# A change to a kernel

A Trainium2 kernel in raw Bass. Each change is traced through the code before it is run; then its result is given, and at the end why.

## The inputs

From the reference program:

~~~python
kernel_name = 'mk_gnn_resnorm_d4_gnn_r8_2075d3'
~~~

The reference program's inputs, by name, type and shape:

~~~text
x: float32 [12500, 32]
src: int32 [212500]
dst: int32 [212500]
edge_attr_32: float32 [212500, 32]
edge_weight: float32 [212500]
L0_gnn_weight: float32 [32, 32]
L1_gnn_W1: float32 [64, 32]
L1_gnn_b1: float32 [32]
L1_gnn_gamma1: float32 [32]
L1_gnn_beta1: float32 [32]
L1_gnn_W2: float32 [32, 32]
L1_gnn_b2: float32 [32]
L1_gnn_gamma2: float32 [32]
L1_gnn_beta2: float32 [32]
L2_gnn_W1: float32 [32, 64]
L2_gnn_b1: float32 [64]
L2_gnn_W2: float32 [64, 32]
L2_gnn_b2: float32 [32]
L3_gnn_lin0_w: float32 [32, 32]
L3_gnn_lin0_b: float32 [32]
L3_gnn_en1_w: float32 [128, 32]
L3_gnn_en1_b: float32 [128]
L3_gnn_en2_w: float32 [1024, 128]
L3_gnn_en2_b: float32 [1024]
L3_gnn_conv_bias: float32 [32]
L3_gnn_gru_wih: float32 [96, 32]
L3_gnn_gru_whh: float32 [96, 32]
L3_gnn_gru_bih: float32 [96]
L3_gnn_gru_bhh: float32 [96]
~~~

## The kernel

This version passes the check below. Parts that the changes do not touch are left out, as marked.

~~~python
from contextlib import ExitStack
import numpy as np
import concourse.bass as bass
from concourse import mybir
ALU = mybir.AluOpType
ACT = mybir.ActivationFunctionType
AX = mybir.AxisListType.X
F32 = mybir.dt.float32
BF16 = mybir.dt.bfloat16
I32 = mybir.dt.int32
P = 128
N = 12500
D = 32
E = 212500
NB = 100
LO = N // NB
CHUNK = 4096
CC = CHUNK // P
NCH = -(-E // CHUNK)
EP = NCH * CHUNK
COLS = EP // P
G = 16
NG = -(-((E + NB * (P - 1)) // P) // G)
NG += NG % 2
TILES = NG * G
SPARE = (EP - E + P - 1) // P
TT = TILES + SPARE
SLOTS = 8
SUB = 32
D0 = -(-NB // SLOTS)
SET = 6
SETS = 4
QB = SET * SETS
NBLK = -(-((E + LO * D0 * (SUB - 1)) // SUB) // (4 * QB))
NQ = NBLK * QB
NSUB = NQ * 4
SB = QB * 4
FILL_D = 48
TD = -(-(NQ + SPARE) // FILL_D) * FILL_D
PW = SLOTS * D
MW = 1 + SUB
SR = 4
DR = 2 + D
# ... lines 44 to 47 left out
W = NB * D
Q = NB // 4
GD = G * D
def build(nc, a, out):
# ... lines 52 to 58 left out
        def sb(self, name, shape, dt=F32):
            return self.enter_context(nc.sbuf_tensor(f"{self.tag}_{name}", shape, dt))
        def ps(self, name, shape, dt=F32):
            return self.enter_context(nc.psum_tensor(f"{self.tag}_{name}", shape, dt))
        def sem(self, name):
            s = self.enter_context(nc.semaphore(f"{self.tag}_{name}"))
            self.sems.append(s)
            return s
        def end(self):
            with nc.Block() as block:
                @block.gpsimd
                def _(pool):
                    for s in self.sems:
                        pool.dma_reset(range(s.num, s.num + 1))
                        pool.sem_clear(s)
# ... lines 74 to 79 left out
    by_dst = dram("by_dst", [P, TD, DR])
# ... lines 81 to 83 left out
    sub_key = dram("sub_key", [NSUB])
    sub_seg = dram("sub_seg", [SB, NBLK, 2 * SB])
# ... lines 86 to 92 left out
    with top:
        def sb(name, shape, dt=F32):
            return top.enter_context(nc.sbuf_tensor(name, shape, dt))
# ... lines 96 to 101 left out
        before = sb("before", [P, P])
# ... lines 103 to 111 left out
        upto = sb("upto", [P, P])
        strip = sb("strip", [P, 4])
        strip_less = sb("strip_less", [P, 4])
        last_one = sb("last_one", [P, 1])
        base = sb("base", [P, D0])
        last_row = sb("last_row", [LO, D0], I32)
        with Phase('const') as ph:
            ramp = ph.sb("ramp", [P, P])
            from_strip = ph.sb("from_strip", [P, 5])
            filled, made, done = ph.sem("filled"), ph.sem("made"), ph.sem("done")
# ... lines 122 to 173 left out
        with Phase('keys') as ph:
# ... lines 175 to 238 left out
            hits, counted, cleared = ph.sem("hits"), ph.sem("counted"), ph.sem("cleared")
# ... lines 240 to 269 left out
            begun = ph.sb("begun", [P, TILES])
# ... lines 271 to 273 left out
            rowed, summed = ph.sem("rowed"), ph.sem("summed")
# ... lines 275 to 279 left out
                def _(pool):
                    pool.iota(tile_no[:, :], [[1, TILES]], base=0, channel_multiplier=0,
                              allow_small_or_imprecise_dtypes=True).then_inc(ramp_s, 1)
# ... lines 283 to 322 left out
        def order(other, bucket_d, lo_d, recs, R, start):
            FILL = max(f for f in range(1, 64) if TT % f == 0)
            FILLS = TT // FILL
            K = NB + 1
            EARLY, PIECE = 8, 512
            with Phase('order_' + other) as ph:
# ... lines 329 to 332 left out
                pos = ph.sb("pos", [P, CC], I32)
                row = ph.sb("row", [P, CC], I32)
                idx = [ph.sb(f"idx{s}", [P, CC], I32) for s in range(2)]
                rec = [ph.sb(f"rec{s}", [P, CC, R]) for s in range(2)]
                far = [ph.sb(f"far{s}", [P, CC], I32) for s in range(2)]
# ... lines 338 to 343 stand in the diff
                d_lo = [ph.sb(f"d_lo{s}", [P, CC], BF16) for s in range(2)]
# ... lines 345 to 352 left out
                keys_in = [ph.sem(f"keys_in{s}") for s in range(2)]
                rec_in = [ph.sem(f"rec_in{s}") for s in range(2)]
                sent = [ph.sem(f"sent{s}") for s in range(2)]
                keys_free, placed, begun, ranked, indexed, packed, free, blank, filled = (
                    ph.sem(n) for n in ("keys_free", "placed", "begun", "ranked", "indexed", "packed", "free",
                                        "blank", "filled"))
                def chunk(ap, c):
                    return ap[bass.ds(c * CHUNK, CHUNK)]
                with nc.Block() as block:
                    @block.sync
                    def _(sp):
# ... lines 364 to 366 left out
                        with sp.Fori(0, NCH // 2) as i:
                            for s in range(2):
# ... lines 369 to 381 left out
                                if R == SR:
                                    of = chunk(a["edge_weight"], c).rearrange("(p t) -> p t", t=CC)
                                    sp.dma_start(wgt[s][:, :], of).then_inc(rec_in[s], 16)
                                else:
                                    of = a["edge_attr_32"][bass.ds(c * CHUNK, CHUNK), :].rearrange("(p t) f -> p t f", t=CC)
                                    sp.dma_start(rec[s][:, :, 2:R], of).then_inc(rec_in[s], 16)
                        sp.wait_ge(filled, 16 * FILLS)
                    @block.vector
                    def _(dve):
                        dve.memset(empty[:, :, :], 0.0)
                        dve.memset(p_zero[:, :], 0.0)
                        dve.memset(nought[:, :], 0.0)
                        dve.tensor_copy(p_iota[:, 0:P], iota_b16[:, :])
# ... lines 395 to 400 stand in the diff
                        with dve.Fori(0, NCH // 2) as i:
                            for s in range(2):
                                c = i * 2 + s
                                dve.wait_ge(keys_in[s], i * 16 + 16)
                                dve.tensor_scalar(hit[0:K, :], bk[s][0:K, :], iota_p[0:K, :], None,
                                                  ALU.is_equal).then_inc(keys_free, 1)
# ... lines 407 to 438 left out
                    def _(pe):
# ... lines 440 to 442 left out
                        with pe.Fori(0, NCH) as c:
# ... lines 444 to 451 left out
                                                start=False, stop=True, skip_group_check=True)
# ... lines 453 to 465 stand in the diff
                        def send(i, s, first=False):
                            pool.wait_ge(indexed, i * 2 + (s + 1))
                            pool.wait_ge(packed, i * 2 + (s + 1))
                            pool.wait_ge(filled, 16 * FILLS)
                            pool.sem_inc(begun, 1)
                            for t in range(CC):
                                pool.indirect_dma_start(rows, bass.IndirectOffsetOnAxis(ap=idx[s][:, t:t + 1], axis=0),
                                                        rec[s][:, t, :], None).then_inc(sent[s], 16)
                                if t == EARLY - 1 and not first:
                                    pool.wait_ge(sent[1 - s], (i + s) * (16 * CC))
                                    pool.sem_inc(free, 1)
                        pool.sem_inc(free, 2)
# ... lines 478 to 485 left out
        with Phase('groups') as ph:
# ... lines 487 to 496 left out
            with nc.Block() as block:
                @block.tensor
                def _(pe):
                    pe.wait_ge(run_ok, 1)
                    pe.matmul(p_ahead[0:LO, 0:1], strict[0:LO, 0:LO], run[:, D0 - 1:D0],
                              start=True, stop=True).then_inc(ahead_ok, 1)
                @block.vector
                def _(dve):
# ... lines 505 to 528 left out
                    dve.tensor_scalar(base[0:LO, :], subs[:, :], float(SUB), None, ALU.mult)
                    dve.tensor_tensor(gap[:, :], gap[:, :], none[:, :], ALU.mult)
                    dve.drain()
                    dve.scalar_tensor_tensor(out=last_row[:, :], in0=run[:, :], scalar=-1.0, in1=gap[:, :],
                                             op0=ALU.add, op1=ALU.add)
# ... lines 534 to 540 stand in the diff
                lrow = [ph.sb(f"lrow{s}", [P, CHUNK], BF16) for s in range(2)]
                lot = [ph.sb(f"lot{s}", [P, CC]) for s in range(2)]
                buc = [ph.sb(f"buc{s}", [P, CC], BF16) for s in range(2)]
                far = [ph.sb(f"far{s}", [P, CC], I32) for s in range(2)]
# ... lines 545 to 551 left out
                now = [ph.sb(f"now{s}", [P, D0]) for s in range(2)]
                chosen = ph.sb("chosen", [P, CC, D0])
                at = ph.sb("at", [P, CC])
                pos = ph.sb("pos", [P, CC], I32)
# ... lines 556 to 562 stand in the diff
                p_at = [ph.ps(f"p_at{s}", [P, 512]) for s in range(2)]
# ... lines 564 to 572 stand in the diff
                    return chunk(ap, c).rearrange("(p t) -> p t", t=CC)
                with nc.Block() as block:
                    @block.sync
                    def _(sp):
                        def keys(c, s):
                            sp.wait_ge(keys_free, c + 1)
                            sp.sem_inc(begun, 1)
                            sp.dma_start(lrow[s][:, :],
                                         chunk(dst_lo16, c)[None, :].broadcast_to([P, CHUNK])).then_inc(keys_in[s], 16)
                            sp.dma_start(lot[s][:, :], by_tile(dst_lo, c)).then_inc(keys_in[s], 16)
                            sp.dma_start(buc[s][:, :], by_tile(dst_bucket, c)).then_inc(keys_in[s], 16)
                        def records(c, s):
                            sp.wait_ge(free, c + 1)
                            sp.sem_inc(begun, 1)
                            of = a["edge_attr_32"][bass.ds(c * CHUNK, CHUNK), :].rearrange("(p t) f -> p t f", t=CC)
# ... lines 588 to 596 stand in the diff
                            keys(i * 2 + 2, 0)
                            records(i * 2 + 1, 1)
# ... lines 599 to 605 stand in the diff
                            c = i * 2 + s
                            dve.wait_ge(keys_in[s], i * 48 + 48)
                            dve.wait_ge(looked, c + 1)
                            dve.tensor_scalar(lo_hit[s][0:K, :], lrow[s][0:K, :], iota_p[0:K, :], None, ALU.is_equal)
                            dve.tensor_tensor(lo_one[s][:, :, :], p_iota[:, None, 0:K].broadcast_to([P, CC, K]),
                                              lot[s][:, :, None].broadcast_to([P, CC, K]), ALU.is_equal)
# ... lines 612 to 635 left out
                        def select(i, s):
                            c = i * 2 + s
                            dve.wait_ge(looked, c + 3)
                            dve.tensor_tensor(chosen[:, :, :], p_at[s][:, 0:CC * D0].rearrange("p (t d) -> p t d", d=D0),
                                              d_one[s][:, :, :], ALU.mult)
                            dve.drain().then_inc(selected, 1)
# ... lines 642 to 645 left out
                            dve.tensor_scalar(row[:, :], pos[:, :], P - 1, None, ALU.bitwise_and)
                            dve.tensor_scalar(pos[:, :], pos[:, :], 7, None, ALU.arith_shift_right)
                            dve.drain()
# ... lines 649 to 661 stand in the diff
                        prepare(0, 1)
                        match(0, 1)
                        select(0, 0)
                        with dve.Fori(1, NCH // 2) as i:
# ... lines 666 to 707 left out
                    def _(act):
                        def chunk_of(i, s):
                            c = i * 2 + s
                            for m in range(PAIRS):
                                act.wait_ge(counted, c * PAIRS + (m + 1))
                                act.copy(now[m % 2][0:K, :], p_now[0:K, 0:D0]).then_inc(copied, 1)
                            act.wait_ge(prepared, c + 1)
                            act.wait_ge(rec_in[s], i * 32 + 32)
                            act.copy(rec[s][:, :, 0].bitcast(I32), far[s][:, :])
                            act.copy(rec[s][:, :, 1], key[s][:, :]).then_inc(packed, 1)
                        act.sem_inc(packed, 2)
                        with act.Fori(0, NCH // 2) as i:
# ... lines 720 to 722 left out
                    def _(pool):
                        rows = by_dst.rearrange("p t r -> (p t) r")
# ... lines 725 to 731 stand in the diff
                                                        rec[s][:, t, :], None).then_inc(sent[s], 16)
                                if t == EARLY - 1 and not first:
                                    pool.wait_ge(sent[1 - s], (i + s) * (16 * CC))
                                    pool.sem_inc(free, 1)
                        pool.sem_inc(free, 2)
# ... lines 737 to 741 left out
                        pool.wait_ge(sent[1], NCH // 2 * 16 * CC)
# ... lines 743 to 756 left out
        def across(name, of, rows=P):
# ... lines 758 to 791 left out
        for t, of in ((wih, a["wih_t"]), (whh, a["whh_t"])):
# ... lines 793 to 849 left out
                    def _(act):
                        act.wait_ge(centred, 1)
                        act.activation(sq[:, :], y[:, :], ACT.Square).then_inc(squared, 1)
                        act.wait_ge(varied, 1)
                        act.activation(v[:, :], v[:, :], ACT.Sqrt, bias=eps_t[0:LO, :],
                                       scale=1.0 / D).then_inc(rooted, 1)
# ... lines 856 to 882 left out
                    def _(act):
                        for q in range(Q):
                            act.wait_ge(t_ok, q + 1)
                            if q >= 2:
                                act.wait_ge(o_ok, q - 1)
                            act.copy(turned[q % 2][:, :], p_t[q % 2][:, 0:LO]).then_inc(c_ok, 1)
                    @block.vector
                    def _(dve):
                        for q in range(Q):
                            dve.wait_ge(o_ok, q + 1)
                            take(dve, q, [p[0:LO, 0:P] for p in p_o[q % 2]]).then_inc(taken, 1)
                ph.end()
        def store_table(tag, parts):
            with Phase(tag) as ph:
                stored = ph.sem("stored")
                with nc.Block() as block:
                    @block.sync
                    def _(sp):
                        for to, of in parts:
                            sp.dma_start(to, of).then_inc(stored, 16)
                        sp.wait_ge(stored, 16 * len(parts))
# ... lines 904 to 907 left out
                def _(dve):
                    dve.memset(t[:, :], 0.0)
# ... lines 910 to 921 left out
        class EdgeNetwork:
# ... lines 923 to 961 left out
            def end(self, sp):
                for s in range(2):
                    sp.wait_ge(self.kept[s], NI * 48 + 48)
# ... lines 965 to 1001 left out
            def copy(self, act, i, s):
                g = i * 2 + s
                act.wait_ge(self.turned, g + 1)
                act.wait_ge(self.mapped, g * 2 + 1)
                act.copy(self.attr_t[s][:, :], self.p_t[:, 0:QG // 4 * P]).then_inc(self.copied, 1)
# ... lines 1007 to 1025 left out
        def gather_sum(tag, meta, mr, tab, off, acc):
            with Phase(tag) as ph:
# ... lines 1028 to 1035 left out
                hits, summed, added, begun = (ph.sem(n) for n in ("hits", "summed", "added", "begun"))
                with nc.Block() as block:
# ... lines 1038 to 1065 left out
                    def _(act):
                        net.start_act(act)
                        with act.Fori(0, NI) as i:
                            for s in range(2):
                                net.split(act, i, s)
                                net.mark(act, i, s)
                                net.copy(act, i, s)
                                net.relu(act, i, s)
# ... lines 1074 to 1117 left out
                    def _(pe):
                        def group(i, s, edges):
# ... lines 1120 to 1127 left out
                            ins.then_inc(summed, 1)
                            if edges:
                                net.times(pe, i, s)
                        pe.sem_inc(summed, 2)
# ... lines 1132 to 1135 left out
                        with pe.Fori(NI, NJ) as i:
                            group(i, 0, False)
# ... lines 1138 to 1191 stand in the diff
                self.pairs = ph.sb("pairs", [width, QB * SUB])
                self.rows = ph.sb("rows", [SB, PW])
                self.total = ph.sb("total", [SB, PW])
                self.seg = ph.sb("seg", [SB, 2 * SB])
                self.seg_in, self.folded, self.rowed, self.joined, self.totalled, self.stored, self.agg_in, self.seg_begun = (
                    ph.sem(n) for n in ("seg_in", "folded", "rowed", "joined", "totalled", "stored", "agg_in", "seg_begun"))
# ... lines 1198 to 1216 left out
            def join(self, pe, n):
                pe.wait_ge(self.rowed, n + 1)
                pe.wait_ge(self.seg_in, n * 16)
                pe.wait_ge(self.totalled, n)
                pe.matmul(self.p_join[0:SB, :], self.seg[:, 0:SB], self.rows[:, :], start=True, stop=False)
                pe.matmul(self.p_join[0:SB, :], self.seg[:, SB:2 * SB], self.total[:, :],
                          start=False, stop=True).then_inc(self.joined, 1)
# ... lines 1224 to 1240 left out
        class PairSums(GroupSums):
# ... lines 1242 to 1255 left out
            def fetch(self, sp, b):
                sp.wait_ge(self.joined, b + 1)
                sp.sem_inc(self.seg_begun, 1)
                of = sub_seg[:, bass.ds(b, 1), :].rearrange("n b m -> n (b m)")
# ... lines 1260 to 1267 left out
            def join(self, pe, n):
                pe.wait_ge(self.turns, n)
                pe.wait_ge(self.seg_in, n * 80)
                pe.wait_ge(self.totalled, n)
                to = self.p_join[0:SB, :].rearrange("n (s o) -> n s o", o=D)
                for j in range(SB // D):
                    pe.matmul(to, self.seg4[:, j, :], self.turned[:, :, j, :], start=j == 0, stop=False)
                pe.matmul(self.p_join[0:SB, :], self.carry[:, :], self.total[:, :],
                          start=False, stop=True).then_inc(self.joined, 1)
        def dst_sum(tag, tab):
            with Phase(tag) as ph:
# ... lines 1279 to 1285 left out
                paired, taken, begun = (ph.sem(n) for n in ("paired", "taken", "begun"))
# ... lines 1287 to 1357 left out
                    def _(dve):
                        sums.start_dve(dve)
                        with dve.Fori(1, NBLK + 1) as b:
                            sums.take_rows(dve, dve.tensor_copy, b)
                            sums.take_total(dve, dve.tensor_copy, b)
# ... lines 1363 to 1378 left out
        def tally(dve, v, sq, squared, n):
# ... lines 1380 to 1385 stand in the diff
            hit = [ph.sb(f"hit{s}", [P, G, LO]) for s in range(2)]
# ... lines 1387 to 1392 left out
            rows_in = [ph.sem(f"rows_in{s}") for s in range(2)]
# ... lines 1394 to 1399 stand in the diff
                    def fetch(g, s):
                        sp.dma_start(mt[s][:, :, :], by_src[:, bass.ds(g * G, G), :]).then_inc(meta_in[s], 16)
                    sp.sem_inc(kept, 2)
                    with sp.Fori(0, NG // 2) as i:
                        for s in range(2):
# ... lines 1405 to 1410 stand in the diff
                        for s in range(2):
                            pool.wait_ge(meta_in[s], i * 16 + 16)
                            pool.wait_ge(tallied, i * 2 + (s + 1))
                            pool.sem_inc(begun, 1)
                            for j in range(G):
                                pool.indirect_dma_start(
                                    xg[s][:, j * D:(j + 1) * D], None, table[:, :],
                                    bass.IndirectOffsetOnAxis(ap=mt[s][:, j, 0:1].bitcast(I32), axis=0)).then_inc(rows_in[s], 16)
                @block.scalar
                def _(act):
                    def store(i, s):
                        act.dma_start(edge_h1[:, bass.ds((i * 2 + s) * GD, GD)], h[s][:, :]).then_inc(stored[s], 16)
# ... lines 1423 to 1461 left out
                def _(dve):
# ... lines 1463 to 1468 left out
                    def join(i, s, again=True):
# ... lines 1470 to 1486 left out
                    with dve.Fori(1, NG // 2 - 1) as i:
                        find(i, 1)
                        join(i, 0)
                        find(i + 1, 0)
                        join(i, 1)
# ... lines 1492 to 1497 stand in the diff
        def norm_terms(dve, s, q, g, be, b, mean, var, root, rooted, scale, shift, varied):
            dve.tensor_scalar(mean, s, 1.0 / E, None, ALU.mult)
            dve.tensor_scalar(var, q, 1.0 / E, None, ALU.mult)
            dve.drain()
            dve.tensor_tensor(shift, mean, mean, ALU.mult)
# ... lines 1503 to 1516 left out
        with Phase("l1s") as ph:
# ... lines 1518 to 1521 left out
            summed, cols_ok, folded, varied, rooted = (ph.sem(n) for n in ("summed", "cols_ok", "folded", "varied", "rooted"))
            with nc.Block() as block:
                @block.tensor
                def _(pe):
                    for k, t in enumerate((sums, squares)):
                        for c in range(4):
                            ins = pe.matmul(p_c[:, k:k + 1], t[:, c * P:(c + 1) * P], ones[:, 0:1],
                                            start=c == 0, stop=c == 3)
                    ins.then_inc(summed, 1)
                    pe.wait_ge(cols_ok, 1)
                    pe.matmul(p_f[:, 0:2], same_f[:, :], cols[:, :], start=True, stop=True).then_inc(folded, 1)
                @block.scalar
                def _(act):
                    act.wait_ge(varied, 1)
                    act.activation(root[:, :], var[:, :], ACT.Sqrt, bias=eps_t[:, :]).then_inc(rooted, 1)
                @block.vector
                def _(dve):
                    dve.wait_ge(summed, 1)
                    dve.tensor_copy(cols[:, :], p_c[:, 0:2]).then_inc(cols_ok, 1)
                    dve.wait_ge(folded, 1)
                    dve.tensor_copy(both[:, :], p_f[:, 0:2])
                    dve.drain()
                    norm_terms(dve, both[:, 0:1], both[:, 1:2], g1c[:, :], be1c[:, :], b1c[:, :], mean[:, :], var[:, :],
                               root[:, :], rooted, scale1[:, :], shift1[:, :], varied)
            ph.end()
        with Phase("l1b") as ph:
# ... lines 1548 to 1554 left out
            p_h = [ph.ps(f"p_h{s}", [P, 512]) for s in range(2)]
            in_ = [ph.sem(f"in_{s}") for s in range(2)]
# ... lines 1557 to 1562 stand in the diff
                    with sp.Fori(0, NG // 2) as i:
                        for s in range(2):
                            g = i * 2 + s
                            sp.wait_ge(turned, g + 1)
                            sp.wait_ge(masked, g + 1)
# ... lines 1568 to 1573 stand in the diff
                        pe.wait_ge(in_[s], i * 32 + 32)
                        pe.wait_ge(relued, i * 2 + (s + 1))
# ... lines 1576 to 1597 left out
                def _(act):
# ... lines 1599 to 1603 left out
                    def square(i, s):
                        g = i * 2 + s
                        act.wait_ge(ready, g + 1)
# ... lines 1607 to 1612 stand in the diff
                        relu(i, 1)
# ... lines 1614 to 1616 left out
                    relu(NG // 2 - 1, 1)
                    square(NG // 2 - 1, 0)
# ... lines 1619 to 1635 stand in the diff
                    dve.memset(sums[:, :], 0.0)
                    dve.memset(squares[:, :], 0.0)
# ... lines 1638 to 1648 stand in the diff
        with Phase("l1u") as ph:
# ... lines 1650 to 1652 left out
            summed, varied, rooted = (ph.sem(n) for n in ("summed", "varied", "rooted"))
            with nc.Block() as block:
                @block.tensor
                def _(pe):
                    for k, t in enumerate((sums, squares)):
                        ins = pe.matmul(p_a[k][:, :], ones[:, :], t[:, :], start=True, stop=True)
                    ins.then_inc(summed, 1)
                @block.scalar
                def _(act):
                    act.wait_ge(varied, 1)
                    act.activation(root[:, :], var[:, :], ACT.Sqrt, bias=eps_t[:, :]).then_inc(rooted, 1)
                @block.vector
                def _(dve):
                    dve.wait_ge(summed, 1)
                    for k in range(2):
                        dve.tensor_reduce(tot[k][:, :], p_a[k][:, :].rearrange("p (t f) -> p f t", f=D), AX, ALU.add)
                    dve.drain()
                    norm_terms(dve, tot[0][:, :], tot[1][:, :], g2r[:, :], be2r[:, :], b2r[:, :], mean[:, :], var[:, :],
                               root[:, :], rooted, scale2[:, :], shift2[:, :], varied)
            ph.end()
        with Phase("l1c") as ph:
# ... lines 1674 to 1679 left out
            hits, moved, relued, summed, added, begun = (ph.sem(n) for n in ("hits", "moved", "relued", "summed", "added", "begun"))
            with nc.Block() as block:
                @block.sync
                def _(sp):
# ... lines 1684 to 1690 stand in the diff
                @block.scalar
                def _(act):
                    with act.Fori(0, NG // 2) as i:
                        for s in range(2):
                            act.wait_ge(moved, i * 2 + (s + 1))
                            act.activation(u[s][:, :], u[s][:, :], ACT.Relu).then_inc(relued, 1)
                @block.vector
                def _(dve):
                    def group(i, s, again=True):
# ... lines 1700 to 1708 left out
                        for j in range(G):
                            if j == 4:
                                dve.drain()
                                dve.tensor_tensor(v, v, shift2[:, None, :].broadcast_to(wide), ALU.add).then_inc(moved, 1)
                            ins = dve.tensor_scalar(hit[s][:, j, :], iota_lo[:, :], mt[s][:, j, 1:2], None, ALU.is_equal)
                            if j == G - 1:
                                ins.then_inc(hits, 1)
                            if again:
                                add(g, s, j)
                    def add(g, s, j):
                        at = dve.snap(add_regs[j], min_val=0, max_val=W - D)
                        to = ACC[0:LO, bass.ds(at, D)]
                        if j == 0:
                            dve.wait_ge(summed, g + 3)
# ... lines 1723 to 1728 stand in the diff
                        group(i, 0)
                        group(i, 1)
                    add_sums(dve, added, summed, p_sum, off_s, ACC, NG - 2, 0)
                    add_sums(dve, added, summed, p_sum, off_s, ACC, NG - 1, 1)
                @block.tensor
                def _(pe):
# ... lines 1735 to 1741 stand in the diff
                                ins = pe.matmul(p_sum[s][0:LO, j * D:(j + 1) * D], hit[s][:, j, :],
                                                u[s][:, j * D:(j + 1) * D], start=True, stop=True)
                            ins.then_inc(summed, 1)
            ph.end()
# ... lines 1746 to 1748 left out
                def _(dve):
                    dve.tensor_tensor(TMP[:, :], X[:, :], y[:, :], ALU.add)
                    dve.drain()
                    dve.memset(ACC[:, :], 0.0)
# ... lines 1753 to 1759 left out
                def _(dve):
                    dve.tensor_scalar(deg[:, :], deg[:, :], 1.0, None, ALU.add).then_inc(one_more, 1)
                    dve.wait_ge(one_more, 1)
                    dve.reciprocal(inv_deg[:, :], deg[:, :])
                    dve.wait_ge(rooted, 1)
                    dve.reciprocal(inv_root[:, :], root[:, :])
                    dve.drain()
                    dve.tensor_tensor(f3(TMP), f3(X), per_bucket(inv_root), ALU.mult)
                @block.scalar
                def _(act):
                    act.wait_ge(one_more, 1)
                    act.activation(root[:, :], deg[:, :], ACT.Sqrt).then_inc(rooted, 1)
            ph.end()
        def gcn_sum(tag, v):
            with Phase(tag) as ph:
                own = ph.sb("own", [LO, W])
                with nc.Block() as block:
                    @block.vector
                    def _(dve):
                        dve.tensor_tensor(f3(ACC), f3(ACC), per_bucket(inv_root), ALU.mult)
                        dve.tensor_tensor(f3(own), f3(v), per_bucket(inv_deg), ALU.mult)
                        dve.drain()
                        dve.tensor_tensor(ACC[:, :], ACC[:, :], own[:, :], ALU.add)
# ... lines 1783 to 1836 left out
                def _(dve):
                    for q in range(Q):
                        dve.wait_ge(o_ok, q + 1)
                        dve.tensor_copy(V[:, q * P:(q + 1) * P], p_o[q % 2][0:LO, 0:P]).then_inc(taken, 1)
                    dve.wait_ge(taken, Q)
                    dve.tensor_tensor(f3(TMP), f3(V), per_bucket(inv_root), ALU.mult)
# ... lines 1843 to 1848 left out
            def _(dve):
                dve.tensor_tensor(f3(V), f3(ACC), b22r[0:LO, None, :].broadcast_to([LO, NB, D]), ALU.add)
                dve.drain()
                dve.tensor_scalar(V[:, :], V[:, :], 0.0, None, ALU.max)
# ... lines 1853 to 1860 left out
            def _(dve):
                dve.tensor_scalar(V[:, :], V[:, :], 0.0, None, ALU.max)
        class StateProducts:
# ... lines 1864 to 1873 left out
            def copy(self, act, q):
                act.wait_ge(self.t_ok, q + 1)
                act.copy(self.state[:, 4 * q:4 * q + 4, 0:D], f3(V)[:, 4 * q:4 * q + 4, :])
                act.copy(state_t[:, q * LO:(q + 1) * LO], self.p_t[:, 0:LO]).then_inc(self.c_ok, 1)
# ... lines 1878 to 1897 left out
                def _(sp):
                    products.store(sp)
                @block.tensor
                def _(pe):
                    products.turn(pe, 0)
                    for q in range(Q):
                        if q + 1 < Q:
                            products.turn(pe, q + 1)
                        products.times(pe, q)
                @block.scalar
                def _(act):
                    for q in range(Q):
                        products.copy(act, q)
                @block.vector
                def _(dve):
                    for q in range(Q):
                        products.take(dve, q)
            ph.end()
        with nc.Fori(0, STEPS) as step:
            with Phase("l3m") as ph:
# ... lines 1918 to 1934 left out
                hit_in, hits, spreads, outers, act_moved, dve_moved, mixed, biased, taken, begun = (ph.sem(n) for n in (
# ... lines 1936 to 1940 left out
                def half(t, x):
                    of = p_outer[(2 * t + x) % 3][:, :].rearrange("p (c n) -> p c n", c=2)
                    return of.rearrange("p c (i n) -> p c i n", n=2 * SLOTS)
                def outer_of(k, j):
                    of = outer[k % 2][:, :, :].rearrange("p i (c j n) -> p c j i n", c=4, n=2 * SLOTS)
# ... lines 1946 to 2150 left out
                    def _(sp):
                        products.store(sp)
# ... lines 2153 to 2226 left out
            def _(dve):
                dve.tensor_tensor(TMP[:, :], X[:, :], V[:, :], ALU.add)
# ... lines 2229 to 2266 left out
~~~

## The check

Each version is built for the chip and then run in the instruction-level simulator with its race detector on. The run must end, and the outputs must be finite and agree with the reference within bounds. A version can fail by a data race, a semaphore race, a deadlock, NaN or inf, wrong values, a read of memory that it has not written, or a refusal by the build. The simulator fills memory that was never written with NaN and refuses most reads of bytes that still belong to an earlier tile. The race detector takes semaphore waits and drains, with what follows from them, as order. Queue order serves between TensorE's matmuls and transposes, except in the row-tile case below; on another engine it does not order a compute instruction's write after an earlier compute instruction's read, whatever the distance. It also counts as data races, when nothing orders them, two engines on one PSUM bank and 32-partition quadrant, reads included; two matmuls from different row tiles of one tiling mode into one bank and quadrant; and two Pool instructions in which different Q7 cores both read or both write the same 16 partitions, the cores being counted from each operand's start partition. A wait on an engine's compute instruction covers its earlier compute instructions. Most reads of SBUF or PSUM bytes last written under another tensor's name are refused, padding included.

## Change 1, to the kernel above

~~~diff
--- before.py
+++ after.py
@@ -338,6 +338,8 @@
                 lot = [ph.sb(f"lot{s}", [P, CC]) for s in range(2)]
                 wgt = [ph.sb(f"wgt{s}", [P, CC]) for s in range(2)]
                 empty = ph.sb("empty", [P, FILL, R])
+                empty_d = ph.sb("empty_d", [P, FILL_D, DR])
+                blank_d, filled_d = ph.sem("blank_d"), ph.sem("filled_d")
                 p_pos = ph.ps("p_pos", [P, 512])
                 p_zero = ph.ps("p_zero", [P, 512])
                 p_run = [ph.ps(f"p_run{s}", [P, PIECE]) for s in range(2)]
@@ -395,6 +397,10 @@
                         dve.drain().then_inc(ends_free, 2)
                         dve.memset(empty[:, :, 0:1].bitcast(I32), N)
                         dve.memset(empty[:, :, 1:2], -1.0).then_inc(blank, 1)
+                        dve.memset(empty_d[:, :, :], 0.0)
+                        dve.drain()
+                        dve.memset(empty_d[:, :, 0:1].bitcast(I32), N)
+                        dve.memset(empty_d[:, :, 1:2], float(LO * D0 * SLOTS)).then_inc(blank_d, 1)
                         for s in range(2):
                             dve.memset(rec[s][:, :, :], 0.0)
                         dve.tensor_copy(carry[:, :], start[:, :]).then_inc(keys_free, 2)
@@ -453,13 +459,20 @@
                             ins.then_inc(tallied, 1)
                     @block.scalar
                     def _(act):
-                        with act.Fori(0, NCH // 2) as i:
-                            for s in range(2):
-                                act.wait_ge(rec_in[s], i * 48 + 48)
-                                ins = act.copy(rec[s][:, :, 0].bitcast(I32), far[s][:, :])
-                                if R == SR:
-                                    act.copy(rec[s][:, :, 2], wgt[s][:, :])
-                                act.copy(rec[s][:, :, 1], lot[s][:, :]).then_inc(packed, 1)
+                        def pack(i, s):
+                            act.wait_ge(rec_in[s], i * 48 + 48)
+                            act.copy(rec[s][:, :, 0].bitcast(I32), far[s][:, :])
+                            act.copy(rec[s][:, :, 2], wgt[s][:, :])
+                            act.copy(rec[s][:, :, 1], lot[s][:, :]).then_inc(packed, 1)
+                        pack(0, 0)
+                        pack(0, 1)
+                        act.wait_ge(blank_d, 1)
+                        with act.Fori(0, TD // FILL_D) as f:
+                            act.dma_start(by_dst[:, bass.ds(f * FILL_D, FILL_D), :], empty_d[:, :, :]).then_inc(filled_d, 16)
+                        with act.Fori(1, NCH // 2) as i:
+                            pack(i, 0)
+                            pack(i, 1)
+                        act.wait_ge(filled_d, 16 * (TD // FILL_D))
                     @block.gpsimd
                     def _(pool):
                         rows = recs.rearrange("p t r -> (p t) r")
@@ -534,7 +547,6 @@
             ph.end()
         def order_groups():
             K = LO + 1
-            FILLS = TD // FILL_D
             EARLY = 8
             PAIRS = CC // 2
             with Phase('order_src') as ph:
@@ -556,7 +568,6 @@
                 row = ph.sb("row", [P, CC], I32)
                 idx = [ph.sb(f"idx{s}", [P, CC], I32) for s in range(2)]
                 rec = [ph.sb(f"rec{s}", [P, CC, DR]) for s in range(2)]
-                empty = ph.sb("empty", [P, FILL_D, DR])
                 p_mask = ph.ps("p_mask", [P, 512])
                 p_iota = ph.ps("p_iota", [P, 512])
                 p_now = ph.ps("p_now", [P, 512])
@@ -564,9 +575,9 @@
                 keys_in = [ph.sem(f"keys_in{s}") for s in range(2)]
                 rec_in = [ph.sem(f"rec_in{s}") for s in range(2)]
                 sent = [ph.sem(f"sent{s}") for s in range(2)]
-                keys_free, prepared, matched, counted, copied, looked, selected, indexed, packed, free, blank, filled, begun = (
+                keys_free, prepared, matched, counted, copied, looked, selected, indexed, packed, free, begun = (
                     ph.sem(n) for n in ("keys_free", "prepared", "matched", "counted", "copied", "looked", "selected",
-                                        "indexed", "packed", "free", "blank", "filled", "begun"))
+                                        "indexed", "packed", "free", "begun"))
                 def chunk(ap, c):
                     return ap[bass.ds(c * CHUNK, CHUNK)]
                 def by_tile(ap, c):
@@ -588,9 +599,6 @@
                             sp.dma_start(rec[s][:, :, 2:DR], of).then_inc(rec_in[s], 16)
                             sp.dma_start(far[s][:, :], by_tile(a["src"], c)).then_inc(rec_in[s], 16)
                         keys(0, 0)
-                        sp.wait_ge(blank, 1)
-                        for f in range(FILLS):
-                            sp.dma_start(by_dst[:, f * FILL_D:(f + 1) * FILL_D, :], empty[:, :, :]).then_inc(filled, 16)
                         with sp.Fori(0, NCH // 2 - 1) as i:
                             keys(i * 2 + 1, 1)
                             records(i * 2, 0)
@@ -599,7 +607,6 @@
                         keys(NCH - 1, 1)
                         records(NCH - 2, 0)
                         records(NCH - 1, 1)
-                        sp.wait_ge(filled, 16 * FILLS)
                     @block.vector
                     def _(dve):
                         def prepare(i, s):
@@ -649,13 +656,10 @@
                             dve.wait_ge(free, c + 1)
                             dve.scalar_tensor_tensor(out=idx[s][:, :], in0=row[:, :], scalar=float(TD),
                                                      in1=pos[:, :], op0=ALU.mult, op1=ALU.add).then_inc(indexed, 1)
-                        dve.memset(empty[:, :, :], 0.0)
                         dve.tensor_copy(p_mask[:, 0:P], strict[:, :])
                         dve.memset(p_mask[:, P:2 * P], 1.0)
                         dve.tensor_copy(p_iota[:, 0:P], iota_b16[:, :])
                         dve.drain()
-                        dve.memset(empty[:, :, 0:1].bitcast(I32), N)
-                        dve.memset(empty[:, :, 1:2], float(LO * D0 * SLOTS)).then_inc(blank, 1)
                         dve.sem_inc(keys_free, 2)
                         prepare(0, 0)
                         match(0, 0)
@@ -725,7 +729,6 @@
                         def send(i, s, first=False):
                             pool.wait_ge(indexed, i * 2 + (s + 1))
                             pool.wait_ge(packed, i * 2 + (s + 3))
-                            pool.wait_ge(filled, 16 * FILLS)
                             pool.sem_inc(begun, 1)
                             for t in range(CC):
                                 pool.indirect_dma_start(rows, bass.IndirectOffsetOnAxis(ap=idx[s][:, t:t + 1], axis=0),
@@ -1138,54 +1141,6 @@
                             group(i, 1, False)
                 ph.end()
         gather_sum("l0", by_src, SR, table, off_s, ACC)
-        with Phase("seg") as ph:
-            PART = 8
-            PARTS = [(k, min(PART, NBLK - k)) for k in range(0, NBLK, PART)]
-            row = ph.sb("row", [SB, NSUB])
-            row_i = ph.sb("row_i", [SB, NSUB], I32)
-            own = ph.sb("own", [SB, NBLK])
-            own_i = ph.sb("own_i", [SB, NBLK], I32)
-            prev = ph.sb("prev", [SB, NBLK])
-            seg = [ph.sb(f"seg{s}", [SB, PART, 2 * SB]) for s in range(2)]
-            keys_in, made = ph.sem("keys_in"), ph.sem("made")
-            stored = [ph.sem(f"stored{s}") for s in range(2)]
-            with nc.Block() as block:
-                @block.sync
-                def _(sp):
-                    sp.dma_start(row[:, :], sub_key[None, :].broadcast_to([SB, NSUB])).then_inc(keys_in, 16)
-                    with nc.allow_non_contiguous_dma(reason="keys by subtile"):
-                        sp.dma_start(own[:, :], sub_key.rearrange("(b n) -> n b", n=SB)).then_inc(keys_in, 16)
-                    for k, (b, n) in enumerate(PARTS):
-                        sp.wait_ge(made, k + 1)
-                        sp.dma_start(sub_seg[:, b:b + n, :], seg[k % 2][:, 0:n, :]).then_inc(stored[k % 2], 16)
-                    for s in range(2):
-                        sp.wait_ge(stored[s], 16 * ((len(PARTS) + 1 - s) // 2))
-                @block.vector
-                def _(dve):
-                    dve.memset(prev[:, :], -1.0)
-                    dve.wait_ge(keys_in, 32)
-                    dve.tensor_copy(own_i[:, :], own[:, :])
-                    dve.tensor_copy(row_i[:, :], row[:, :])
-                    dve.drain()
-                    dve.tensor_scalar(own_i[:, :], own_i[:, :], 3, None, ALU.arith_shift_right)
-                    dve.tensor_scalar(row_i[:, :], row_i[:, :], 3, None, ALU.arith_shift_right)
-                    dve.drain()
-                    dve.tensor_copy(own[:, :], own_i[:, :])
-                    dve.tensor_copy(row[:, :], row_i[:, :])
-                    dve.drain()
-                    dve.tensor_copy(prev[:, 1:NBLK], own[:, 0:NBLK - 1])
-                    dve.drain()
-                    for k, (b0, n) in enumerate(PARTS):
-                        if k >= 2:
-                            dve.wait_ge(stored[k % 2], 16 * (k // 2))
-                        for b in range(b0, b0 + n):
-                            dve.scalar_tensor_tensor(out=seg[k % 2][:, b - b0, 0:SB], in0=row[:, b * SB:(b + 1) * SB],
-                                                     scalar=own[:, b:b + 1], in1=upto[0:SB, 0:SB],
-                                                     op0=ALU.is_equal, op1=ALU.mult)
-                            ins = dve.tensor_scalar(seg[k % 2][:, b - b0, SB:2 * SB], row[:, b * SB:(b + 1) * SB],
-                                                    prev[:, b:b + 1], last_one[0:SB, :], ALU.is_equal, ALU.mult)
-                        ins.then_inc(made, 1)
-            ph.end()
         class GroupSums:
             def __init__(self, ph, width, one, p_fold, p_join):
                 self.one, self.p_fold, self.p_join = one, p_fold, p_join
@@ -1380,6 +1335,7 @@
             dve.tensor_tensor(sums[:, :], sums[:, :], v, ALU.add)
             dve.wait_ge(squared, n)
             return dve.tensor_tensor(squares[:, :], squares[:, :], sq, ALU.add)
+        group_top, before_top = sb("group_top", [SB, NBLK]), sb("before_top", [SB, NBLK])
         with Phase("l1a") as ph:
             mt = [ph.sb(f"mt{s}", [P, G, SR]) for s in range(2)]
             xg = [ph.sb(f"xg{s}", [P, GD]) for s in range(2)]
@@ -1394,6 +1350,8 @@
             stored = [ph.sem(f"stored{s}") for s in range(2)]
             hits, turned, copied, near, ready, squared, tallied, begun, kept = (ph.sem(n) for n in (
                 "hits", "turned", "copied", "near", "ready", "squared", "tallied", "begun", "kept"))
+            own, own_i = ph.sb("own", [SB, NBLK]), ph.sb("own_i", [SB, NBLK], I32)
+            own_in = ph.sem("own_in")
             with nc.Block() as block:
                 @block.sync
                 def _(sp):
@@ -1405,6 +1363,8 @@
                             sp.wait_ge(tallied, i * 2 + (s + 1))
                             sp.sem_inc(begun, 1)
                             fetch(i * 2 + s, s)
+                    with nc.allow_non_contiguous_dma(reason="keys by subtile"):
+                        sp.dma_start(own[:, :], sub_key.rearrange("(b n) -> n b", n=SB)).then_inc(own_in, 16)
                 @block.gpsimd
                 def _(pool):
                     with pool.Fori(0, NG // 2) as i:
@@ -1492,6 +1452,17 @@
                     find(NG // 2 - 1, 1)
                     join(NG // 2 - 1, 0)
                     join(NG // 2 - 1, 1)
+                    dve.wait_ge(own_in, 16)
+                    dve.memset(before_top[:, :], -1.0)
+                    dve.tensor_copy(own_i[:, :], own[:, :])
+                    dve.drain()
+                    dve.tensor_scalar(own_i[:, :], own_i[:, :], 3, None, ALU.arith_shift_right)
+                    dve.drain()
+                    dve.tensor_copy(own[:, :], own_i[:, :])
+                    dve.drain()
+                    dve.tensor_scalar(group_top[:, :], own[:, :], float(SLOTS), float(SLOTS), ALU.mult, ALU.add)
+                    dve.drain()
+                    dve.tensor_copy(before_top[:, 1:NBLK], group_top[:, 0:NBLK - 1])
                     for s in range(2):
                         dve.wait_ge(stored[s], NG // 2 * 16)
             ph.end()
@@ -1557,6 +1528,12 @@
             stored = [ph.sem(f"stored{s}") for s in range(2)]
             turned, masked, relued, mapped, ready, squared, tallied, begun = (ph.sem(n) for n in (
                 "turned", "masked", "relued", "mapped", "ready", "squared", "tallied", "begun"))
+            PART = 8
+            PARTS = [(k, min(PART, NBLK - k)) for k in range(0, NBLK, PART)]
+            row = ph.sb("row", [SB, NSUB])
+            seg = [ph.sb(f"seg{s}", [SB, PART, 2 * SB]) for s in range(2)]
+            keys_in, made = ph.sem("keys_in"), ph.sem("made")
+            seg_kept = [ph.sem(f"seg_kept{s}") for s in range(2)]
             with nc.Block() as block:
                 @block.sync
                 def _(sp):
@@ -1568,6 +1545,25 @@
                             sp.sem_inc(begun, 1)
                             sp.dma_start(h[s][:, :], edge_h1[:, bass.ds(g * GD, GD)]).then_inc(in_[s], 16)
                             sp.dma_start(mt[s][:, :, :], by_src[:, bass.ds(g * G, G), :]).then_inc(in_[s], 16)
+                @block.gpsimd
+                def _(pool):
+                    pool.wait_ge(keys_in, 16)
+                    for k, (b0, n) in enumerate(PARTS):
+                        if k >= 2:
+                            pool.wait_ge(seg_kept[k % 2], 16 * (k // 2))
+                        for b in range(b0, b0 + n):
+                            own_to, far_to = seg[k % 2][:, b - b0, 0:SB], seg[k % 2][:, b - b0, SB:2 * SB]
+                            pool.tensor_scalar(own_to, row[:, b * SB:(b + 1) * SB], group_top[:, b:b + 1], None, ALU.is_lt)
+                            pool.tensor_scalar(far_to, row[:, b * SB:(b + 1) * SB], before_top[:, b:b + 1], last_one[0:SB, :],
+                                               ALU.is_lt, ALU.mult)
+                        pool.drain()
+                        of = seg[k % 2][:, 0:n, 0:SB]
+                        pool.tensor_tensor(of, of, upto[0:SB, None, 0:SB].broadcast_to([SB, n, SB]),
+                                           ALU.mult).then_inc(made, 1)
+                        pool.wait_ge(made, k + 1)
+                        pool.dma_start(sub_seg[:, b0:b0 + n, :], seg[k % 2][:, 0:n, :]).then_inc(seg_kept[k % 2], 16)
+                    for s in range(2):
+                        pool.wait_ge(seg_kept[s], 16 * ((len(PARTS) + 1 - s) // 2))
                 @block.tensor
                 def _(pe):
                     def turn(i, s):
@@ -1607,6 +1603,7 @@
                         act.wait_ge(tallied, g + 1)
                         act.activation(sq[s][:, :], h2[s][:, :], ACT.Square).then_inc(squared, 1)
                         act.dma_start(edge_h2[:, bass.ds(g * GD, GD)], h2[s][:, :]).then_inc(stored[s], 16)
+                    act.dma_start(row[:, :], sub_key[None, :].broadcast_to([SB, NSUB])).then_inc(keys_in, 16)
                     act.sem_inc(relued, 2)
                     relu(0, 0)
                     with act.Fori(0, NG // 2 - 1) as i:
@@ -1619,17 +1616,19 @@
                     square(NG // 2 - 1, 1)
                 @block.vector
                 def _(dve):
-                    def join(i, s, again=True):
-                        g = i * 2 + s
+                    def mask(i, s):
                         dve.wait_ge(in_[s], i * 32 + 32)
                         dve.tensor_scalar(real[s][:, :], mt[s][:, :, 1], 0.0, None, ALU.is_ge).then_inc(masked, 1)
-                        dve.drain()
+                    def join(i, s, again=True, next_to=True):
+                        g = i * 2 + s
                         if again:
                             dve.wait_ge(stored[s], i * 16)
                         dve.wait_ge(mapped, g + 1)
                         dve.tensor_tensor(h2[s][:, :].rearrange("p (t f) -> p t f", f=D),
                                           p_h[s][:, :].rearrange("p (t f) -> p t f", f=D),
                                           real[s][:, :, None].broadcast_to([P, G, D]), ALU.mult).then_inc(ready, 1)
+                        if next_to:
+                            mask(i + s, 1 - s)
                         dve.wait_ge(ready, g + 1)
                         dve.wait_ge(tallied, g + 2)
                         tally(dve, h2[s][:, :], sq[s][:, :], squared, g + 1).then_inc(tallied, 1)
@@ -1638,11 +1637,14 @@
                     dve.memset(ACC[:, :], 0.0)
                     dve.drain().then_inc(tallied, 2)
                     dve.sem_inc(masked, 2)
+                    mask(0, 0)
                     join(0, 0, again=False)
                     join(0, 1, again=False)
-                    with dve.Fori(1, NG // 2) as i:
+                    with dve.Fori(1, NG // 2 - 1) as i:
                         join(i, 0)
                         join(i, 1)
+                    join(NG // 2 - 1, 0)
+                    join(NG // 2 - 1, 1, next_to=False)
                     for s in range(2):
                         dve.wait_ge(stored[s], NG // 2 * 16)
             ph.end()
@@ -1684,7 +1686,7 @@
                     with sp.Fori(0, NG // 2) as i:
                         for s in range(2):
                             g = i * 2 + s
-                            sp.wait_ge(summed, g + 1)
+                            sp.wait_ge(hits, g + 1)
                             sp.sem_inc(begun, 1)
                             sp.dma_start(h[s][:, :], edge_h2[:, bass.ds(g * GD, GD)]).then_inc(in_[s], 16)
                             sp.dma_start(mt[s][:, :, :], by_src[:, bass.ds(g * G, G), :]).then_inc(in_[s], 16)
@@ -1723,6 +1725,7 @@
                         dve.wait_ge(added, g * G + (j + AHEAD))
                         dve.tensor_tensor(to, to, p_sum[s][0:LO, j * D:(j + 1) * D], ALU.add).then_inc(added, 1)
                     dve.sem_inc(added, AHEAD)
+                    dve.sem_inc(hits, 2)
                     group(0, 0, again=False)
                     group(0, 1, again=False)
                     with dve.Fori(1, NG // 2) as i:
@@ -1735,7 +1738,7 @@
                     pe.sem_inc(summed, 2)
                     with pe.Fori(0, NG // 2) as i:
                         for s in range(2):
-                            pe.wait_ge(hits, i * 2 + (s + 1))
+                            pe.wait_ge(hits, i * 2 + (s + 3))
                             pe.wait_ge(relued, i * 2 + (s + 1))
                             pe.wait_ge(added, (i * 2 + s) * G + G)
                             for j in range(G):
~~~

### Trace

1. Hunks in order.
- `order`: adds `empty_d`, `blank_d`, `filled_d`; ScalarE's packing becomes `pack`, with the `by_dst` fill between trips.
- `order_groups`: loses `empty`, `blank`, `filled` and their waits.
- Phase `seg`: removed.
- Top level: `group_top`, `before_top`, [96, 86].
- l1a: `own`, `own_i`, `own_in`, one load, a VectorE tail.
- l1b: `row`, `seg`, `keys_in`, `made`, `seg_kept`, a Pool program, a ScalarE load; `join` is split into `mask` and `join`, and a `dve.drain()` goes.
- l1c: the sync engine waits on `hits` instead of `summed`; `hits` starts at 2 and PE waits for `+3`.

2. Sizes. NCH = 52, EP = 212992, SPARE = 4. NBLK = ceil(8215/96) = 86, NQ = 2064, NSUB = 8256. TD = 44·48 = 2112, so 44 fills. `empty_d` is 48·34·4 = 6528 B per partition. In l1b, `row` takes 33024 B and both `seg` 12288 B. The removed phase held two such rows, so growth there is moderate; the full total cannot be formed.

3. Fill of `by_dst`. Does ScalarE read `empty_d` complete? VectorE zeroes it, drains, writes columns 0 and 1, and the last write raises `blank_d`; `act.wait_ge(blank_d, 1)` precedes the DMAs. The 44 DMAs hit disjoint columns and share `filled_d`, but the only wait is for the whole 704, so no partial count matters. That wait stands before the block ends, so the scatters of `order_groups` come after the fill landed. `pack(0,0)` and `pack(0,1)` need only `rec_in`, which rests on the initial `free` of 2; no cycle appears. `pack` always copies `wgt`, which matches R == SR for `by_src`; the call itself is left out.

4. `order_groups`. Waits removed: `blank` on sync, `filled` on sync and Pool. `by_dst` is filled in an earlier phase, which replaces them. The `dve.drain()` after the `p_mask` and `p_iota` writes remains before `sem_inc(keys_free, 2)`. No printed use of the removed names is left.

5. l1a tail. `own_in` ≥ 16 precedes the read of `own`. Each of copy, shift, copy back, scale, and shifted copy is separated by a drain. The `before_top` memset is separated from its overwrite by several drains. group_top = 8·(own >> 3) + 8. The Pool reads come phases later.

6. Values of the new `seg`. `row < group_top` means row's group ≤ own group. Times `upto`, equality follows if groups ascend with subtile number, as the slot layout suggests. For block 0, `before_top` = -1 gives 0. The writer of `sub_key` is left out, so the monotone tail rests on unseen lines.

7. Pool program. `pool.wait_ge(keys_in, 16)` guards `row`. All operands start at partition 0 in SBUF, so each core keeps its own 16 partitions. A drain precedes the in-place multiply; `made` ≥ k+1 precedes the DMA. Slot reuse: k = 2 waits `seg_kept[0]` ≥ 16, k = 4 waits 32, one DMA in flight per slot. With 11 parts the final waits are 96 and 80, which match 6 and 5 stores. Nothing open here.

8. l1b, `masked` counts. Initial 2; the load of chunk g waits g+1, meaning masks 0..g-2 are done. `mask(i + s, 1 - s)` from chunk 0 gives chunk 1, from chunk 1 gives chunk 2 = (1, 0). The last call has `next_to=False`, so 110 masks are made for NG = 110. No hang.

9. Is the overwrite of `real[1-s]` safe? `mask` for g+1 writes it during `join` of g; its last reader is the `h2` multiply of g-1, and `join` of g-1 waited `ready` ≥ g. The wait closes that.

10. Does the `h2` multiply see `real[s]` finished? Formerly the `tensor_scalar` was followed by `dve.drain()`. Now VectorE issues, for chunk 0:
- `mask(0, 0)`: wait `in_[0]` ≥ 32, write `real[0]`, increment `masked`;
- `join(0, 0, again=False)`: `dve.wait_ge(mapped, 1)`, then `tensor_tensor(h2[0], p_h[0], real[0])`.
The only wait between them is `mapped`. Could it imply the mask? PE's product of chunk 0 follows `in_[0]` ≥ 32 and `relued`; the printed load path waits `masked` ≥ 1, which `dve.sem_inc(masked, 2)` satisfies before any mask. So printed increments give no path from the mask to `mapped`. PE's remaining lines 1576 to 1597 are left out; nothing printed has PE or the relu need the mask.

11. Middle trip, g = 10. `join(9)` issues `h2(9)`, `mask(10)`, wait `ready` ≥ 10, wait `tallied` ≥ 11, sums, wait `squared` ≥ 10, squares. `ready` 10 is the multiply before `mask(10)`. `tallied` starts at 2, so 11 covers tally 8, also older. `squared` 10 comes from a ScalarE instruction behind `ready` 10. Then `join(10)` waits `stored[0]` for chunk 8 and `mapped` 11. None comes after `mask(10)`. The Trainium skill's VectorE page says the pipeline flush does not make a same-engine read-after-write safe without a semaphore, and that one intervening op removed the effect in its measurement. Chunk 0 has not even that op between. The check accepts only waits and drains on VectorE. This is an unordered write and read of `real[0]`.

12. l1c. For the sync engine, `hits` ≥ g+1 means the last use of `mt` for g-2 was issued and completed, and `h` was read earlier; the load is covered. But the old `summed` wait also implied through `in_[s]` that PE was done with `hit[s]` and `u[s]` of g-2. In `group`, `hit[s][:, 0, :]` is written before `add(g, s, 0)` waits `summed` ≥ g+3. Whether another wait stands in lines 1700 to 1708 is unseen, so this is a second possible race, met later. PE's `hits` ≥ g+3 with the initial 2 is the right count.

13. Weighing. The fill, the Pool program and the l1a tail hold in the printed lines. The removed drain leaves `real[s]` written and read on VectorE with no wait covering the write, starting at the first chunk of l1b on every schedule. It comes before the l1c doubt, which is of the same kind. A data race in l1b on `real` is the forecast; an unseen PE wait on `masked` would overturn it.

Verdict before the run: it fails with a data race (chance of passing: 8 in 100).

### Result

The version failed with a data race.

~~~text
RaceCondition: Single-core race (core 0)
READ(l1b_real0) without proper synchronization with prior op WRITE(l1b_real0) which is DVE instruction #9887, but this READ is only synchronized with DVE instructions through #9886.
Prior Instruction I-7193 : DVE TensorScalarPtr wait:S[l1b_in_0]>=32 out=[dt.float32@l1b_real0_set:[[16, 128], [1, 16]]] in=[dt.float32@l1b_mt0_set+1:[[64, 128], [4, 16]], 0] op0=AluOpType.is_ge reverse0=False op1=AluOpType.bypass reverse1=False apply_transpose=False is_tensor_scalar_addr=False is_scalar_tensor_tensor=False is_tensor_tensor_scan=False negate_second_output=False  update:S[l1b_masked]++1
Current Instruction I-7195 : DVE TensorTensor wait:S[l1b_mapped]>=1 out=[dt.float32@l1b_h20_set:[[512, 128], [1, 512]]] in=[dt.float32@l1b_p_h0_set:[[512, 128], [1, 512]], dt.float32@l1b_real0_set:[[16, 128], [1, 16], [0, 32]]] op=AluOpType.mult  update:S[l1b_ready]++1
~~~

## Trying a fix

Steps 10 and 11 found this: READ(l1b_real0) is the multiply I-7195, held only by S[l1b_mapped]>=1. The write is DVE #9887, I-7193, which raises S[l1b_masked]; the read is synchronized only through #9886. Step 12's likely sibling in l1c, on `hit[s]` and `u[s]`, is mended too.

~~~diff
--- before.py
+++ after.py
@@ -1624,4 +1624,5 @@
                         if again:
                             dve.wait_ge(stored[s], i * 16)
+                        dve.wait_ge(masked, g + 3)
                         dve.wait_ge(mapped, g + 1)
                         dve.tensor_tensor(h2[s][:, :].rearrange("p (t f) -> p t f", f=D),
@@ -1700,4 +1701,5 @@
                 def _(dve):
                     def group(i, s, again=True):
+                        dve.wait_ge(summed, i * 2 + (s + 1))
                         g = (i - 1) * 2 + s
                         if again:
~~~

`masked` starts at 2, so the mask of chunk g brings it to g + 3, and that mask is issued before `join` of g: no hang. In l1c, `summed` at chunk + 1 means PE has finished the chunk two back, which the old load already required before VectorE began, so no new cycle should arise; the first two waits rest on the initial 2. The remaining risk is a fault in left-out lines or wrong values if the keys in `sub_key` do not ascend. Chance of passing: 85 in 100.

The patched version passed the check.

The run confirms the l1b cure, which adds only the missing wait; the patched version was not run on a chip. The l1c wait rests on a guess at lines 1700 to 1708 and was never tested alone, so it may be more order than needed. It holds VectorE at the head of `group` until TensorE has finished the chunk two back. The printed `add` asks for that same count, but only after `hit[s][:, 0, :]` has been written. The earlier load on `hits` stays. The printed lines show no other place to mend.

## Why change 1 failed

The deciding rule is the check's: on VectorE only waits and drains, with what follows from them, are order. The Trainium skill's VectorE page says that the pipeline flush does not make a same-engine read-after-write safe, and reports stale reads on trn2. Before the change, the `dve.drain()` behind the `tensor_scalar` protected the pair.

On a chip. The read also waits for TensorE's `mapped`, which likely gives the small mask time to land, and later chunks have instructions in between, so harm is unclear (not run).

The trace in hindsight. The forecast was right. Step 10 decided it: it shows that the initial 2 on `masked` cuts the path through the load. Step 11 carries it to later chunks; the message names only chunk 0.

One false number, harmless: step 2, "NBLK = ceil(8215/96)". The code floors 262875 by 32 to 8214 first; the result is still 86.

Step 3 (the `order` call), step 6 (`sub_key` ascending) and step 12 rested on left-out lines. The patched version puts a wait on `summed` at the head of `group` in l1c, so its pass does not tell whether step 12's possible race was one. The pass does settle, for the simulator, the fill and the Pool program. The failing run's message settles the doubt about PE's unseen waits: none of them orders the mask of chunk 0 before `mapped`.

To carry over. When a VectorE write is moved ahead of its reader and the drain between them goes, look for another drain between the two, or a wait that counts that write or a later VectorE compute instruction, with the semaphore's initial credit included. Another engine's semaphore helps only if its increment follows, directly or through a chain of waits, from such a wait or drain.
